# A change to a kernel

A Trainium2 kernel in raw Bass. Each change is traced through the code before it is run; then its result is given, and at the end why.

## The inputs

From the reference program:

~~~python
kernel_name = 'mk_adaln_ffn_d2_seqx_r8_ae1ce8'
~~~

The reference program's inputs, by name, type and shape:

~~~text
x: float32 [64, 32, 512]
cond_128: float32 [64, 128]
fside_S_0: float32 [32]
L0_cond_W0: float32 [128, 128]
L0_cond_b0: float32 [128]
L0_cond_W1: float32 [128, 128]
L0_cond_b1: float32 [128]
L0_cond_W2: float32 [128, 8]
L0_cond_b2: float32 [8]
L0_cond_weight: float32 [8, 32, 32, 1]
L0_cond_bias_k: float32 [8, 32]
L0_ffn_gate_q: int32 [1376, 512]
L0_ffn_gate_scale: float32 [1376]
L0_ffn_gate_A: float32 [512, 32]
L0_ffn_gate_B: float32 [32, 1376]
L0_ffn_up_q: int32 [1376, 512]
L0_ffn_up_scale: float32 [1376]
L0_ffn_up_A: float32 [512, 32]
L0_ffn_up_B: float32 [32, 1376]
L0_ffn_down_q: int32 [512, 1376]
L0_ffn_down_scale: float32 [512]
L0_ffn_down_A: float32 [1376, 32]
L0_ffn_down_B: float32 [32, 512]
L1_cond_weight: float32 [32, 8, 9]
L1_cond_c_weight: float32 [32, 128]
L1_ffn_weight: float32 [512, 512]
~~~

## The kernel

This version passes the check below. Parts that the changes do not touch are left out, as marked.

~~~python
from contextlib import ExitStack
from concourse import mybir
F32 = mybir.dt.float32
F32R = mybir.dt.float32r
BF16 = mybir.dt.bfloat16
I32 = mybir.dt.int32
ACT = mybir.ActivationFunctionType
ALU = mybir.AluOpType
AX_X = mybir.AxisListType.X
P = 128
B, S, H = 64, 32, 512
TOKENS = B * S
I = 1376
R = 32
EXPERTS = 8
TAPS, PAD = 9, 4
CONV_GROUPS = 4
Q_ZERO, Q_STEP, LR_SCALE = 7.5, 0.005, 0.02
FP8_MAX, AMAX_MIN = 448.0, 1e-12
HC = H // P
IC = -(-I // P)
GROUPS = TOKENS // P
GB = P // S
TILE = 512
TILES = TOKENS // TILE
TG = TILE // P
PHASES = H // P
SHIFTS = 3
Q = 2 * GB
# ... lines 30 to 37 stand in the diff
XMAX, WMAX = PHASES * GROUPS, PHASES * GROUPS + 2
W_SPREAD = 5
W_EACH = 3
W_STEPS = 4
ROUND_SCALE, ROUND_MIN = 2.0 ** 20, 1.5 * 2.0 ** 14
COND_WIDTHS = (B, P, P, EXPERTS, 1, 1, EXPERTS)
COND_AT = tuple(sum(COND_WIDTHS[:n]) for n in range(len(COND_WIDTHS)))
COND_COLS = sum(COND_WIDTHS)
OB = P // S
def width(ic):
# ... lines 48 to 54 stand in the diff
        def sem(name):
            return ctx.enter_context(nc.semaphore(name))
        ps = ctx.enter_context(nc.psum_tensor("ps", [P, 8, 512], F32))
        x_nat = sb("x_nat", [P, GROUPS, H], F32)
        conv_wt = sb("conv_wt", [P, SHIFTS, 2, P], F32R)
        ctx_rhs = sb("ctx_rhs", [P, GB, S], F32R)
        ctx_pick = sb("ctx_pick", [P, GROUPS], F32R)
        stage = sb("stage", [P, 2, H], F32R)
        diag = sb("diag", [P, P], F32)
        ident = sb("ident", [P, P], F32)
        ones = sb("ones", [P, P], F32)
        y_buf = sb("y_buf", [P, 2, H], F32)
        small = sb("small", [P, 9], F32)
        amax = sb("amax", [P, WMAX + HC], F32)
        x1_hi = sb("x1_hi", [P, HC, TILE], F32R)
        x1_lo = sb("x1_lo", [P, HC, TILE], F32R)
        down_w = sb("down_w", [P, IC, H], F32R)
        gate_b4 = sb("gate_b4", [P, I], F32R)
        up_b4 = sb("up_b4", [P, I], F32R)
        down_b4 = sb("down_b4", [P, H], F32R)
        lr_a_w = sb("lr_a_w", [P, HC, 2, 2, R], F32R)
        down_a_w = sb("down_a_w", [P, IC, 2, R], F32R)
        down_sb = sb("down_sb", [P, H], F32)
        agg_b = sb("agg_b", [P, TOKENS], F32)
        mix = sb("mix", [P, GROUPS, P], F32)
        a_buf = sb("a_buf", [P, 2, TILE], F32)
        b_buf = sb("b_buf", [P, 2, TILE], F32)
        sel = sb("sel", [P, P], F32R)
# ... lines 83 to 88 left out
        up_w = sb("up_w", [P, HC * I], F32R, phase1)
        h_hi = sb("h_hi", [P, IC, TILE], F32R, phase1)
        h_lo = sb("h_lo", [P, IC, TILE], F32R, phase1)
        phase1.close()
        early = ExitStack()
        pad_gate = sb("pad_gate", [P, 2 * HC * I], F32, early)
        cond_in_sb = sb("cond_in_sb", [P, COND_COLS], F32, early)
        h0 = sb("h0", [P, B], F32, early)
        h1 = sb("h1", [P, B], F32, early)
        logits = sb("logits", [B, EXPERTS], F32, early)
# ... lines 99 to 114 stand in the diff
        stage_up_b = sb("stage_up_b", [P, I], F32, early)
        stage_down_b = sb("stage_down_b", [P, H], F32, early)
        stage_down_a = sb("stage_down_a", [P, IC, R], F32, early)
        stage_conv = sb("stage_conv", [P, SHIFTS, P], F32, early)
        early.close()
        cond_sb, w0_sb, w1_sb, w2_sb, b0_sb, b1_sb, b2_sb = (
            cond_in_sb[0:rows, COND_AT[n]:COND_AT[n] + COND_WIDTHS[n]]
            for n, rows in enumerate((P, P, P, P, P, P, B)))
# ... lines 123 to 133 left out
        xt = [t[:] for t in xt_own] + [
            t[:].rearrange("p c t -> p (c t)")[:, 0:Q * (P + 2)].rearrange("p (q n) -> p q n", q=Q)
            for t in (x1_hi, x1_lo)]
# ... lines 137 to 139 left out
        ffn_f = mix[:].rearrange("p g q -> p (g q)")
        ffn_q = agg_b[:, 0:TOKENS // 2].bitcast(BF16)
        w_abs16 = agg_b[:, TOKENS // 2:TOKENS // 2 + H // 2].bitcast(BF16)
        w_m16 = agg_b[:, TOKENS // 2 + H // 2:TOKENS // 2 + H].bitcast(BF16)
# ... lines 144 to 149 stand in the diff
        scale_in = sem("scale_in")
        down_in = sem("down_in")
        conv_in = sem("conv_in")
        q_in = [sem(f"q_in{n}") for n in range(RING)]
        ffn_in = sem("ffn_in")
        out_done = [sem(f"out_done{n}") for n in range(2)]
        const_set = sem("const_set")
        mix_zero = sem("mix_zero")
        h0_mm, h0_act = sem("h0_mm"), sem("h0_act")
        h1_mm, h1_act = sem("h1_mm"), sem("h1_act")
        logit_mm = sem("logit_mm")
        soft = sem("soft")
# ... lines 162 to 171 stand in the diff
        scale_ready = sem("scale_ready")
        lra_hi, lra_ready = sem("lra_hi"), sem("lra_ready")
        lrb_hi, lrb_ready = sem("lrb_hi"), sem("lrb_ready")
        down_hi, down_ready = sem("down_hi"), sem("down_ready")
        conv_hi, conv_ready = sem("conv_hi"), sem("conv_ready")
        cond_mm = sem("cond_mm")
        xs_ready = sem("xs_ready")
        x1_hi_ready, x1_lo_ready = sem("x1_hi_ready"), sem("x1_lo_ready")
        p_mm, p_hi_ready, p_lo_ready = sem("p_mm"), sem("p_hi_ready"), sem("p_lo_ready")
        sel_mm, t4_hi_ready, t4_lo_ready = sem("sel_mm"), sem("t4_hi_ready"), sem("t4_lo_ready")
        q_mm, l_mm = sem("q_mm"), sem("l_mm")
        ag_ready, au_ready = sem("ag_ready"), sem("au_ready")
# ... lines 184 to 211 left out
        def slot_width(n):
            kind, ic = slots[n]
# ... lines 214 to 216 left out
        def slot_dram(n):
            kind, ic = slots[n]
            a = {"gate": gate_q, "up": up_q, "down": down_q}[kind]
            return a[:, H * ic:H * ic + slot_width(n)]
        def slot_weights(n):
            kind, ic = slots[n]
            w = {"gate": gate_w[:], "up": up_w[:], "down": down_w[:].rearrange("p c n -> p (c n)")}[kind]
            return w[:, H * ic:H * ic + slot_width(n)]
        def bank(ic, n):
            return 4 * (ic % 2) + n
        split_buf = [a_buf[:, 1, :], b_buf[:, 1, :], a_buf[:, 0, :], b_buf[:, 0, :]]
        pa = [h_hi[:, IC - 2, :], h_lo[:, IC - 2, :]]
        high_rows, low_rows = (slice(0, 64), slice(64, P)), (slice(64, P), slice(0, 64))
        t4 = [h_hi[:, IC - 1, :], h_lo[:, IC - 1, :]]
        steps = [(sum(STEPS[:n]), k) for n, k in enumerate(STEPS)]
        def by_chunk(ap, k):
            return ap[:, 0:k * H].rearrange("p (c q) -> p c q", c=HC)
        def conv_out(g, part):
            banks = ps[:, 2 * (g % 2):2 * (g % 2) + 2, :].rearrange("p k (b m n) -> p (k b) m n", b=2, m=2)
            return banks[:, :, part, :]
        def plain(ap):
# ... lines 238 to 253 stand in the diff
            sp.dma_start(cond_in_sb[:], cond_pack).then_inc(cond_in, 16)
# ... lines 255 to 273 stand in the diff
                load_slot(n)
            sp.dma_start(down_sb[:], down_s).then_inc(down_in, 16)
            sp.dma_start(stage_down_a[:].rearrange("p c r -> p (c r)"), down_a).then_inc(down_in, 16)
            sp.dma_start(stage_down_b[:], down_b).then_inc(down_in, 16)
            sp.dma_start(stage_conv[:].rearrange("p s n -> p (s n)"), conv_w).then_inc(conv_in, 16)
# ... lines 279 to 285 stand in the diff
                load_slot(n)
            sp.wait_ge(q_ready, 3 * IC)
            for t in range(2, TILES):
                sp.dma_start(x_nat[:, t * TG:(t + 1) * TG, :], x_tile(x, t)).then_inc(x_in[t], 16)
            def store(g):
                sp.wait_ge(stage_hi_ready, g + 1)
                sp.wait_ge(stage_lo_ready, g + 1)
                sp.dma_start(turned[g].rearrange("m p h -> p m h"), plain(stage[:])).then_inc(stored, 16)
            def load(g):
                sp.wait_ge(stored, 16 * (g + 1))
                if g < XT:
                    sp.wait_ge(q_mm, 2 * TILES * IC)
                    sp.wait_ge(xt_zero, XT)
                else:
                    sp.wait_ge(conv_mm, g - XT + 1)
# ... lines 301 to 303 left out
            for g in range((TILES - 1) * TG):
                if g == (TILES - 1) * TG - 1:
                    sp.wait_ge(cond_mm, TILES * HC)
                    sp.dma_start(ffn_f, ffn_w).then_inc(ffn_in, 16)
# ... lines 308 to 317 left out
            for n, (g, k) in enumerate(steps):
                sp.wait_ge(o_ready, n + 1)
                sp.dma_start(out[g * P:(g + k) * P, :].rearrange("(k p) h -> p k h", p=P),
                             o_buf[:, n % 2, 0:k * H].rearrange("p (k h) -> p k h", k=k)).then_inc(out_done[n % 2], 16)
            for n in range(2):
                sp.wait_ge(out_done[n], 16 * len(range(n, len(steps), 2)))
        @block.tensor
        def _(pe):
            mm = nc.tensor.matmul
# ... lines 327 to 329 left out
            pe.wait_ge(const_set, 1)
            keep_clock(WARM[0])
            pe.wait_ge(cond_in, 16)
            mm(ps[:, 0, 0:B], w0_sb, cond_sb, start=True, stop=True).then_inc(h0_mm, 1)
            keep_clock(WARM[1])
            pe.wait_ge(h0_act, 1)
            mm(ps[:, 1, 0:B], w1_sb, h0[:], start=True, stop=True).then_inc(h1_mm, 1)
            keep_clock(WARM[2])
            pe.wait_ge(h1_act, 1)
# ... lines 339 to 362 stand in the diff
                pe.wait_ge(pd_hi_ready, t + 1)
                pe.wait_ge(pd_lo_ready, t + 1)
                mm(ps[:, 7, :], sel[:], pd[:], start=True, stop=True).then_inc(seld_mm, 1)
            def down_low_rank(t, j):
# ... lines 367 to 369 left out
                mm(ps[:, 6 + j % 2, :], t4d[:, j * P:(j + 1) * P], down_b4[:],
                   start=True, stop=True).then_inc(down_l_mm, 1)
            def down(t, j):
                if j == 0:
                    pe.wait_ge(u_ready, t * IC + IC - 1)
                    if t == 0:
                        pe.wait_ge(down_ready, 1)
                if j >= 2:
                    pe.wait_ge(y_ready, t * TG + j - 1)
                for ic in range(IC):
# ... lines 380 to 388 left out
                    for part in (h_hi, h_lo):
                        first, end = ic == 0 and part is h_hi, ic == IC - 1 and part is h_lo
                        if j == 0:
                            low = mm(ps[0:2 * R, 6, :], down_a_w[0:k, ic].rearrange("p m r -> p (m r)"),
                                     part[0:k, ic, :], start=first, stop=end)
                        last = mm(ps[:, 4 + j % 2, :], part[0:k, ic, j * P:(j + 1) * P], down_w[0:k, ic, :],
                                  start=first, stop=end)
                if j == 0:
                    low.then_inc(pd_mm, 1)
# ... lines 398 to 413 stand in the diff
                   start=True, stop=True).then_inc(l_mm, 1)
            def spread(diagonal, to, mm_sem):
                pe.wait_ge(diagonal, 1)
                mm(ps[:, to, 0:P], ones[:], diag[:], start=True, stop=True).then_inc(mm_sem, 1)
            def convolve(g):
                pe.wait_ge(xt_in[g % XT], 16 * (g // XT + 1))
                if g == 0:
                    pe.wait_ge(conv_ready, 1)
                    pe.wait_ge(ctx_ready, 2)
                    pe.wait_ge(u_ready, TILES * IC)
                if g >= 2:
                    pe.wait_ge(z_ready, g - 1)
                for b in range(GB):
# ... lines 427 to 432 left out
                    if b % 2 == 1:
                        last = mm(bank_out[:, :, 0:P].rearrange("p b (f o) -> p b f o", f=PHASES),
                                  ctx_pick[:, g:g + 1].to_broadcast([P, P]),
                                  ctx_rhs[:, b - 1:b + 1].unsqueeze(2).to_broadcast([P, 2, PHASES, S]),
                                  start=False, stop=True)
                last.then_inc(conv_mm, 1)
            keep_clock(WARM[4])
            pe.wait_ge(mix_ready, 2)
# ... lines 441 to 470 stand in the diff
                    pe.wait_ge(y_ready, t * TG)
# ... lines 472 to 486 stand in the diff
                for ic in range(2, IC):
                    for m in range(2):
# ... lines 489 to 501 stand in the diff
                            convolve(CONV_FROM[j] + n)
            spread(x_diag, 6, x_row_mm)
            pe.wait_ge(wq_step, W_STEPS * HC)
            for n, (g, k) in enumerate(steps):
# ... lines 506 to 508 left out
                for j in range(k):
                    for c in range(HC):
                        last = mm(ps[:, 2 * (n % 2) + j, :], by_chunk(q_fp8[:, n % 2], k)[:, c, j * P:(j + 1) * P],
                                  ffn_q[:, c * H:(c + 1) * H], start=c == 0, stop=c == HC - 1)
                last.then_inc(ffn_mm, 1)
# ... lines 514 to 557 stand in the diff
                    activation(t4[m], ps[:, bank(1, 2 * m + 1), :], copy).then_inc(t4_hi_ready, 1)
            def convolution_high():
                act.wait_ge(conv_in, 4 * 16)
                activation(conv_wt[:, :, 0, :], stage_conv[:], copy).then_inc(conv_hi, 1)
                activation(ctx_pick[:], stage_mask[:, GB:], copy).then_inc(ctx_ready, 1)
                act.wait_ge(ctx_full, 1)
                activation(ctx_rhs[:].rearrange("p b o -> p (b o)"), y_buf[:, 1, 0:P], copy).then_inc(ctx_hi, 1)
            def down_parts_high(t):
                act.wait_ge(pd_mm, t + 1)
                activation(pd[0:2 * R, :], ps[0:2 * R, 6, :], copy, scale=LR_SCALE).then_inc(pd_hi_ready, 1)
            def down_high(t):
                act.wait_ge(seld_mm, t + 1)
                activation(t4d[:], ps[:, 7, :], copy).then_inc(t4d_hi_ready, 1)
            def h_high(t, ic):
# ... lines 572 to 574 left out
                activation(h_hi[0:k, ic, :], a_buf[0:k, ic % 2, :], copy).then_inc(h_hi_ready, 1)
            def stage_high(g):
# ... lines 577 to 579 left out
                activation(stage[:, 0, :], x_nat[:, g, :], copy).then_inc(stage_hi_ready, 1)
            def conv_low(g):
                act.wait_ge(conv_mm, g + 1)
                if g == 0:
                    act.wait_ge(h_ready, TILES * IC)
                if g >= 2:
                    act.wait_ge(z_ready, g - 1)
                activation(conv_part[:, g % 2, :].rearrange("p (b n) -> p b n", b=GB), conv_out(g, 1),
                           copy).then_inc(part_out, 1)
            for t in range(TILES):
                if t > 0:
                    x_a_high(t)
                else:
                    act.wait_ge(scale_ready, 2)
# ... lines 594 to 601 stand in the diff
                    activation(a_buf[0:k, ic % 2, :], ps[0:k, bank(ic, 0), :], copy,
                               scale=gate_sc[0:k, ic:ic + 1]).then_inc(ag_ready, 1)
# ... lines 604 to 611 stand in the diff
                        stage_high(t * TG - 1)
                    if ic == 1 and t == 0:
                        convolution_high()
                    act.wait_ge(g_ready, n + 1)
                    activation(a_buf[0:k, ic % 2, :], a_buf[0:k, ic % 2, :], ACT.Silu).then_inc(silu_ready, 1)
                    if t == TILES - 1 and W_SPREAD <= ic < W_SPREAD + HC:
                        c = ic - W_SPREAD
                        if c == 0:
                            act.wait_ge(w_steps, 5)
                        else:
                            act.wait_ge(wq_step, (c - 1) * W_STEPS + 1)
# ... lines 623 to 626 left out
                for j in range(TG):
                    if j == 0 and t < TILES - 1:
# ... lines 629 to 633 left out
                    if t == TILES - 1:
                        first, end = CONV_FROM[j], CONV_FROM[j] + CONV_AFTER[j]
# ... lines 636 to 640 left out
                        stage_high(t * TG + j)
                        for g in range(first + before, end):
# ... lines 643 to 646 left out
                    act.wait_ge(m_ready, n - 1)
                activation(by_chunk(v16[:, n % 2], k), t_t[:, :, g * P:(g + k) * P], ACT.Abs,
                           scale=x_round).then_inc(v_ready, 1)
# ... lines 650 to 664 stand in the diff
                                        ALU.subtract).then_inc(stage_lo_ready, 1)
            for t in range(TILES):
                for ic in range(IC):
                    n = t * IC + ic
                    k = width(ic)
# ... lines 670 to 675 stand in the diff
                    n = t * TG + j
                    pool.wait_ge(y_ready, n + 1)
                    nc.gpsimd.tensor_tensor(x_nat[:, n, :], y_buf[:, j % 2, :], x_nat[:, n, :],
                                            ALU.add).then_inc(x2_ready, 1)
                    if j < TG - 1:
                        stage_low(n)
            for n, (g, k) in enumerate(steps):
# ... lines 683 to 687 left out
                nc.gpsimd.tensor_tensor(q_raw[:, n % 2, 0:k * H], v_plus[:, n % 2, 0:k * H], m16[:, n % 2, 0:k * H],
                                        ALU.subtract).then_inc(q_raw_ready, 1)
        @block.vector
        def _(dve):
            v = nc.vector
            v.memset(ones[:], 1.0).then_inc(const_set, 1)
            dve.wait_ge(cond_in, 16)
            dve.wait_ge(logit_mm, 1)
            v.tensor_tensor(logits[:], ps[0:B, 2, 0:EXPERTS], b2_sb, ALU.add).then_inc(soft, 1)
            dve.wait_ge(soft, 1)
            v.tensor_reduce(stat[:, 0:1], logits[:], AX_X, ALU.max, negate=True).then_inc(soft, 1)
            dve.wait_ge(exp_done, 1)
            v.reciprocal(stat[:, 2:3], stat[:, 1:2]).then_inc(soft, 1)
            dve.wait_ge(soft, 3)
            v.tensor_scalar(att[:], probs[:], stat[:, 2:3], None, ALU.mult).then_inc(soft, 1)
            dve.wait_ge(att_tr, 1)
# ... lines 704 to 714 stand in the diff
                v.tensor_scalar(slot_weights(n), slot(n), Q_ZERO, None, ALU.subtract).then_inc(q_ready, 1)
            def split_mixed(t):
                for c in range(HC):
# ... lines 718 to 723 stand in the diff
            def split_low(t, c):
                dve.wait_ge(x1_hi_ready, t * HC + c + 1)
                v.tensor_tensor(x1_lo[:, c, :], split_buf[c], plain(x1_hi[:, c, :]),
                                ALU.subtract).then_inc(x1_lo_ready, 1)
            def x_a_low(t):
                for m in range(2):
# ... lines 730 to 762 stand in the diff
                                ALU.subtract).then_inc(conv_ready, 1)
                dve.wait_ge(ctx_hi, 1)
                low = ctx_rhs[B:P].rearrange("p b o -> p (b o)")
                v.tensor_tensor(low, y_buf[B:P, 1, 0:P], plain(low), ALU.subtract).then_inc(ctx_ready, 1)
            def down_scaled(t, j):
                n = t * TG + j
# ... lines 769 to 771 left out
                v.tensor_tensor(y_buf[:, j % 2, :], ps[:, 4 + j % 2, :], down_sb[:], ALU.mult).then_inc(yq_ready, 1)
            def down_parts_low(t):
                dve.wait_ge(pd_hi_ready, t + 1)
                v.scalar_tensor_tensor(pd[2 * R:P, :], ps[0:2 * R, 6, :], LR_SCALE, plain(pd[0:2 * R, :]), ALU.mult,
                                       ALU.subtract).then_inc(pd_lo_ready, 1)
            def down_low(t):
                dve.wait_ge(t4d_hi_ready, t + 1)
                v.tensor_tensor(t4d[64:P, :], ps[64:P, 7, :], plain(t4d[64:P, :]), ALU.subtract).then_inc(
                    t4d_lo_ready, 1)
            def down_sum(t, j):
# ... lines 782 to 784 left out
                v.tensor_tensor(y_buf[:, j % 2, :], ps[:, 6 + j % 2, :], y_buf[:, j % 2, :],
                                ALU.add).then_inc(y_ready, 1)
# ... lines 787 to 811 left out
            def round_weight(n):
# ... lines 813 to 821 left out
                elif n % W_STEPS == 2:
                    v.tensor_tensor(w_m16, w_plus, w_m16, ALU.subtract).then_inc(wq_step, 1)
# ... lines 824 to 826 left out
            def conv_sum(g):
                dve.wait_ge(part_out, g + 1)
                if g == 0:
                    dve.wait_ge(q_mm, 2 * TILES * IC)
                v.tensor_tensor(t_t[:, :, g * P:(g + 1) * P].rearrange("p f (b o) -> p b f o", b=GB),
                                conv_out(g, 0).rearrange("p b (f o) -> p b f o", f=PHASES),
                                conv_part[:, g % 2, :].rearrange("p (b f o) -> p b f o", b=GB, f=PHASES),
                                ALU.add).then_inc(z_ready, 1)
# ... lines 835 to 837 left out
            for t in range(TILES):
                if t > 0:
                    x_a_low(t)
                for m in range(2):
                    dve.wait_ge(t4_hi_ready, 2 * t + m + 1)
                    v.tensor_tensor(t4[m][64:P], ps[64:P, bank(1, 2 * m + 1), :], plain(t4[m][64:P]),
                                    ALU.subtract).then_inc(t4_lo_ready, 1)
                for ic in range(IC):
                    n = t * IC + ic
                    k = width(ic)
# ... lines 848 to 859 stand in the diff
                    dve.wait_ge(au_ready, n + 1)
                    dve.wait_ge(l_mm, 2 * n + 2)
                    v.tensor_tensor(b, ps[0:k, bank(ic, 3), :], b, ALU.add).then_inc(u_ready, 1)
                    dve.wait_ge(silu_ready, n + 1)
                    dve.wait_ge(u_ready, n + 1)
                    v.tensor_tensor(a, a, b, ALU.mult).then_inc(h_ready, 1)
                    if t == TILES - 1:
# ... lines 867 to 872 left out
                            weight_scale()
                        if ic >= W_SPREAD:
                            first = W_EACH * (ic - W_SPREAD)
# ... lines 876 to 882 stand in the diff
                    for n in range(XT):
                        for at in (0, P + 1):
                            last = v.memset(plain(xt[n][:, :, at:at + 1]), 0.0)
                        last.then_inc(xt_zero, 1)
                down_parts_low(t)
# ... lines 888 to 893 stand in the diff
                        down_low(t)
                    down_sum(t, j)
                    if j == 2 and t + 1 < TILES:
                        split_mixed(t + 1)
                    if t == TILES - 1 and 0 < j < TG - 1:
                        for n in range(CONV_AFTER[j]):
                            conv_sum(CONV_FROM[j] + n)
            n = GROUPS - 1
            dve.wait_ge(y_ready, n + 1)
            v.tensor_tensor(x_nat[:, n, :], y_buf[:, n % 2, :], x_nat[:, n, :], ALU.add).then_inc(x2_ready, 1)
            dve.wait_ge(stage_hi_ready, n + 1)
            v.tensor_tensor(stage[:, 1, :], x_nat[:, n, :], plain(stage[:, 0, :]),
                            ALU.subtract).then_inc(stage_lo_ready, 1)
            for g in range(CONV_FROM[-1], GROUPS):
                conv_sum(g)
            dve.wait_ge(amax_ready, GROUPS)
# ... lines 910 to 912 left out
            v.tensor_scalar(x_round, x_inv, FP8_MAX, ROUND_SCALE, ALU.mult,
                            ALU.mult).then_inc(x_scale_ready, 1)
            v.tensor_scalar(x_scale, x_inv, FP8_MAX, None, ALU.mult).then_inc(x_scale_ready, 1)
            v.tensor_scalar(out_scale, x_max, 1.0 / FP8_MAX, None, ALU.mult).then_inc(x_scale_ready, 1)
# ... lines 917 to 919 left out
            def subtract(n, k):
# ... lines 921 to 964 left out
def kernel(x, cond_128, fside_S_0, L0_cond_W0, L0_cond_b0, L0_cond_W1, L0_cond_b1, L0_cond_W2, L0_cond_b2,
# ... lines 966 to 999 left out
    batch_mask = np.concatenate([row % GB == np.arange(GB), row // GB == np.arange(GROUPS)],
                                axis=1).astype(np.float32)
    sel = (np.arange(P)[:, None] % R == np.arange(P)[None, :] % R).astype(np.float32)
    arrays = {
# ... lines 1004 to 1013 left out
        "ffn_w": a(L1_ffn_weight)[order][:, order].reshape(HC, P, H).transpose(1, 0, 2).reshape(P, -1),
        "batch_mask": batch_mask, "ident": np.eye(P, dtype=np.float32), "sel": sel,
    }
    arrays = {f"in_{k}": np.ascontiguousarray(v) for k, v in arrays.items()}
    nc = bacc.Bacc("TRN2", target_bir_lowering=False, num_devices=1, dynamic_dma_scratch_size=1024)
    aps = [nc.dram_tensor(k, v.shape, mybir.dt.from_np(v.dtype), kind="ExternalInput").ap()
# ... lines 1020 to 1026 stand in the diff
    return result.reshape(B, S, H)
~~~

## The check

Each version is built for the chip and then run in the instruction-level simulator with its race detector on. The run must end, and the outputs must be finite and agree with the reference within bounds. A version can fail by a data race, a semaphore race, a deadlock, NaN or inf, wrong values, a read of memory that it has not written, or a refusal by the build. The simulator fills memory that was never written with NaN and refuses most reads of bytes that still belong to an earlier tile.

## Change 1, to the kernel above

~~~diff
--- before.py
+++ after.py
@@ -30,8 +30,10 @@
 CG = S // CONV_GROUPS
 STEPS = (1,) + (2,) * (GROUPS // 2 - 1) + (1,)
 RING = 8
-WARM = (5, 4, 1, 7, 4)
-BIAS_BANK = (4, 5, 7, 6)
+WARM = (5, 2, 1, 6, 2)
+MIX_BANK, BIAS_BANK = 5, 4
+FIRST_BANK = (6, 3, 7, MIX_BANK)
+EARLY = 6
 XT = 4
 CONV_AFTER = (3, 3, 2, 8)
 CONV_FROM = tuple(sum(CONV_AFTER[:j]) for j in range(TG))
@@ -48,7 +50,7 @@
     return min(P, I - ic * P)
 def build(nc, x, cond_pack, cond_w, bias_k, gate_q, up_q, gate_s, up_s,
           lr_a, gate_b, up_b, down_q, down_s, down_a, down_b, conv_w, ctx_w, fside, ffn_w,
-          batch_mask, ident_in, sel_in, turned, out):
+          batch_mask, ident_in, sel_in, turned, bias_row, out):
     with ExitStack() as ctx:
         def sb(name, shape, dt, stack=ctx):
             return stack.enter_context(nc.sbuf_tensor(name, shape, dt))
@@ -99,16 +101,16 @@
         probs = sb("probs", [B, EXPERTS], F32, early)
         att = sb("att", [B, EXPERTS], F32, early)
         att_t = sb("att_t", [EXPERTS, B], F32, early)
-        stat = sb("stat", [B, 4], F32, early)
+        stat = sb("stat", [B, 6], F32, early)
         bias_k_sb = sb("bias_k_sb", [EXPERTS, S], F32, early)
         cond_w_sb = sb("cond_w_sb", [EXPERTS, S // OB, P], F32, early)
-        att_bias = sb("att_bias", [EXPERTS, B, S], F32, early)
+        att_bias = sb("att_bias", [EXPERTS, TILE // S, S], F32, early)
         stage_lr_a = sb("stage_lr_a", [P, HC, 2, R], F32, early)
         stage_sel = sb("stage_sel", [P, P], F32, early)
         stage_mask = sb("stage_mask", [P, GB + GROUPS], F32, early)
         stage_side = sb("stage_side", [P, S], F32, early)
         stage_ctx_w = sb("stage_ctx_w", [P, S], F32, early)
-        used = 4 * (COND_COLS + 2 * B + 3 * EXPERTS + B + 4 + S + S // OB * P + B * S + HC * 2 * R + P
+        used = 4 * (COND_COLS + 2 * B + 3 * EXPERTS + B + 6 + S + S // OB * P + TILE + HC * 2 * R + P
                     + GB + GROUPS + S + S)
         pad_h = sb("pad_h", [P, (4 * IC * TILE - used) // 4 + 32], F32, early)
         stage_gate_b = sb("stage_gate_b", [P, I], F32, early)
@@ -144,6 +146,7 @@
         w_plus = agg_b[:, TOKENS // 2 + H:TOKENS // 2 + 2 * H]
         cond_in = sem("cond_in")
         mixw_in = sem("mixw_in")
+        sel_w_in = sem("sel_w_in")
         x_in = [sem(f"x_in{t}") for t in range(TILES)]
         lr_in = sem("lr_in")
         lrb_in = [sem(f"lrb_in{m}") for m in range(2)]
@@ -162,10 +165,10 @@
         exp_done = sem("exp_done")
         att_tr = sem("att_tr")
         att_ready = sem("att_ready")
-        att_rest = sem("att_rest")
         mix_mm = sem("mix_mm")
-        mix_ready = sem("mix_ready")
+        mix_ready, mix_saved, mix_rest = sem("mix_ready"), sem("mix_saved"), sem("mix_rest")
         aggb_mm, aggb_ready = sem("aggb_mm"), sem("aggb_ready")
+        row_mm, row_ready, row_stored, row_in = sem("row_mm"), sem("row_ready"), sem("row_stored"), sem("row_in")
         ctx_mm, ctx_sum, ctx_full = sem("ctx_mm"), sem("ctx_sum"), sem("ctx_full")
         ctx_hi, ctx_ready = sem("ctx_hi"), sem("ctx_ready")
         q_ready = sem("q_ready")
@@ -238,16 +241,12 @@
             return ap.bitcast(F32)
         def x_tile(dram, t):
             return dram[t * TILE:(t + 1) * TILE, :].rearrange("(g p) h -> p g h", p=P)
-        def expert_bias(engine, b0, b1):
-            return engine.tensor_tensor(
-                att_bias[:, b0:b1], att_t[:, b0:b1].unsqueeze(2).to_broadcast([EXPERTS, b1 - b0, S]),
-                bias_k_sb[:].unsqueeze(1).to_broadcast([EXPERTS, b1 - b0, S]), ALU.mult)
-        def spread_mix(copy, q, args):
-            for b in range(GB):
-                src = ps[q * S:(q + 1) * S, 5, :].rearrange("p (o g b) -> p b g o", g=GROUPS, b=GB)[:, b]
-                dst = mix[b * S:(b + 1) * S, :, b * S:(b + 1) * S].rearrange("p g (o q) -> p q g o", q=OB)[:, q]
-                last = copy(dst, src, *args)
-            return last
+        def mix_cells(src, q, b, g0, g1):
+            cells = src[q * S:(q + 1) * S, :].rearrange("p (o g b) -> p b g o", g=GROUPS, b=GB)[:, b, g0:g1]
+            blocks = mix[b * S:(b + 1) * S, g0:g1, b * S:(b + 1) * S].rearrange("p g (o q) -> p q g o", q=OB)[:, q]
+            return blocks, cells
+        mix_kept = plain(stage[:, 0, :])
+        row_sb = y_buf[0:B, 1, P:P + S]
         block = ctx.enter_context(nc.Block())
         @block.sync
         def _(sp):
@@ -255,19 +254,18 @@
             sp.dma_start(cond_w_sb[:].rearrange("k o p -> k (o p)"), cond_w).then_inc(mixw_in, 16)
             sp.dma_start(bias_k_sb[:], bias_k).then_inc(mixw_in, 16)
             sp.dma_start(ident[:], ident_in).then_inc(lr_in, 16)
-            sp.dma_start(stage_sel[:], sel_in).then_inc(lr_in, 16)
             sp.dma_start(stage_lr_a[:].rearrange("p c m r -> p (c m r)"), lr_a).then_inc(lr_in, 16)
-            sp.dma_start(x_nat[:, 0:TG, :], x_tile(x, 0)).then_inc(x_in[0], 16)
             def load_slot(n):
                 if n >= RING:
                     sp.wait_ge(q_ready, n - RING + 1)
                 sp.dma_start(slot(n), slot_dram(n)).then_inc(q_in[n % RING], 16)
+            load_slot(0)
+            sp.dma_start(x_nat[:, 0:TG, :], x_tile(x, 0)).then_inc(x_in[0], 16)
+            for n in range(1, 4):
+                load_slot(n)
             sp.dma_start(stage_gate_b[:], gate_b).then_inc(lrb_in[0], 16)
-            for n in range(2):
-                load_slot(n)
             sp.dma_start(stage_up_b[:], up_b).then_inc(lrb_in[1], 16)
-            for n in range(2, 4):
-                load_slot(n)
+            sp.dma_start(stage_sel[:], sel_in).then_inc(sel_w_in, 16)
             sp.dma_start(gate_sc[:], gate_s).then_inc(scale_in, 16)
             sp.dma_start(up_sc[:], up_s).then_inc(scale_in, 16)
             for n in range(4, RING):
@@ -279,7 +277,14 @@
             sp.dma_start(stage_mask[:], batch_mask).then_inc(conv_in, 16)
             sp.dma_start(stage_side[:], fside).then_inc(conv_in, 16)
             sp.dma_start(stage_ctx_w[:], ctx_w).then_inc(conv_in, 16)
-            for n in range(RING, 2 * IC):
+            sp.wait_ge(row_ready, 1)
+            sp.dma_start(bias_row, row_sb).then_inc(row_stored, 16)
+            for n in range(RING, RING + 3):
+                load_slot(n)
+            sp.wait_ge(row_stored, 16)
+            sp.dma_start(agg_b[:, TILE:], bias_row.rearrange("b o -> (b o)")[TILE:].partition_broadcast(P)
+                         ).then_inc(row_in, 16)
+            for n in range(RING + 3, 2 * IC):
                 load_slot(n)
             sp.dma_start(x_nat[:, TG:2 * TG, :], x_tile(x, 1)).then_inc(x_in[1], 16)
             for n in range(2 * IC, 3 * IC):
@@ -339,24 +344,25 @@
             mm(ps[0:B, 2, 0:EXPERTS], h1[:], w2_sb, start=True, stop=True).then_inc(logit_mm, 1)
             keep_clock(WARM[3])
             pe.wait_ge(soft, 4)
-            pe.wait_ge(lr_in, 3 * 16)
+            pe.wait_ge(lr_in, 2 * 16)
             nc.tensor.transpose(ps[0:EXPERTS, 3, 0:B], att[:], ident[0:B, 0:B]).then_inc(att_tr, 1)
             pe.wait_ge(att_ready, 1)
             pe.wait_ge(mixw_in, 2 * 16)
             for o in range(S // OB):
-                last = mm(ps[:, 5, o * B:(o + 1) * B], cond_w_sb[:, o, :], att_t[:], start=True, stop=True)
+                last = mm(ps[:, MIX_BANK, o * B:(o + 1) * B], cond_w_sb[:, o, :], att_t[:], start=True, stop=True)
             last.then_inc(mix_mm, 1)
-            def mixed_bias(t):
-                mm(ps[:, BIAS_BANK[t], :], ones[0:EXPERTS, :],
-                   att_bias[:].rearrange("k b s -> k (b s)")[:, t * TILE:(t + 1) * TILE],
-                   start=True, stop=True).then_inc(aggb_mm, 1)
             pe.wait_ge(att_ready, 2)
-            mixed_bias(0)
+            mm(ps[:, BIAS_BANK, :], ones[0:EXPERTS, :], att_bias[:].rearrange("k b s -> k (b s)"),
+               start=True, stop=True).then_inc(aggb_mm, 1)
+            mm(ps[0:B, 2, 0:S], att_t[:], bias_k_sb[:], start=True, stop=True).then_inc(row_mm, 1)
             def condition(t):
                 pe.wait_ge(x_in[t], 16)
                 for c in range(HC):
+                    to = FIRST_BANK[c] if t == 0 else c
+                    if to == MIX_BANK:
+                        pe.wait_ge(mix_saved, 1)
                     for g in range(t * TG, (t + 1) * TG):
-                        last = mm(ps[:, c, (g % TG) * P:(g % TG + 1) * P], x_nat[:, g, c * P:(c + 1) * P],
+                        last = mm(ps[:, to, (g % TG) * P:(g % TG + 1) * P], x_nat[:, g, c * P:(c + 1) * P],
                                   mix[:, g, :], start=True, stop=True)
                     last.then_inc(cond_mm, 1)
             def down_repeat(t):
@@ -398,16 +404,19 @@
                 last.then_inc(down_mm, 1)
                 if j > 0:
                     down_low_rank(t, j)
-            def quantised(t, ic, m):
-                if t == 0:
+            def quantised_chunk(t, ic, m, c):
+                if t == 0 and c == 0:
                     pe.wait_ge(q_ready, 2 * ic + m + 1)
                 w = (gate_w, up_w)[m]
                 k = width(ic)
+                for part in (x1_hi, x1_lo):
+                    last = mm(ps[0:k, bank(ic, 2 * m), :], w[:, H * ic + c * k:H * ic + (c + 1) * k],
+                              part[:, c, :], start=c == 0 and part is x1_hi, stop=c == HC - 1 and part is x1_lo)
+                if c == HC - 1:
+                    last.then_inc(q_mm, 1)
+            def quantised(t, ic, m):
                 for c in range(HC):
-                    for part in (x1_hi, x1_lo):
-                        last = mm(ps[0:k, bank(ic, 2 * m), :], w[:, H * ic + c * k:H * ic + (c + 1) * k],
-                                  part[:, c, :], start=c == 0 and part is x1_hi, stop=c == HC - 1 and part is x1_lo)
-                last.then_inc(q_mm, 1)
+                    quantised_chunk(t, ic, m, c)
             def low_rank(t, ic, m):
                 w = (gate_b4, up_b4)[m]
                 mm(ps[0:width(ic), bank(ic, 2 * m + 1), :], w[:, ic * P:ic * P + width(ic)], t4[m],
@@ -441,30 +450,33 @@
             condition(0)
             def context():
                 pe.wait_ge(conv_in, 4 * 16)
-                pe.wait_ge(aggb_ready, 1)
                 for m in range(2):
-                    last = mm(ps[m * B:(m + 1) * B, 4, 0:S], cond_sb, stage_ctx_w[:], start=True, stop=True)
+                    last = mm(ps[m * B:(m + 1) * B, 3, 0:S], cond_sb, stage_ctx_w[:], start=True, stop=True)
                 last.then_inc(ctx_mm, 1)
-                pe.wait_ge(aggb_ready, 3)
             for t in range(TILES):
                 if t == 0:
                     pe.wait_ge(lra_ready, 1)
+                    pe.wait_ge(aggb_ready, 1)
+                    pe.wait_ge(row_ready, 1)
                 for c in range(HC):
-                    if t == 0 and c > 0:
-                        if c == 1:
-                            pe.wait_ge(att_rest, 1)
-                        mixed_bias(c)
                     pe.wait_ge(x1_hi_ready, t * HC + c + 1)
                     pe.wait_ge(x1_lo_ready, t * HC + c + 1)
                     for part in (x1_hi, x1_lo):
                         last = mm(ps[:, bank(0, 1), :], lr_a_w[:, c].rearrange("p m v r -> p (m v r)"),
                                   part[:, c, :], start=c == 0 and part is x1_hi,
                                   stop=c == HC - 1 and part is x1_lo)
-                last.then_inc(p_mm, 1)
-                quantised(t, 0, 0)
-                quantised(t, 0, 1)
+                    if c == HC - 1:
+                        last.then_inc(p_mm, 1)
+                    if t == 0:
+                        quantised_chunk(0, 0, 0, c)
+                        quantised_chunk(0, 0, 1, c)
+                        quantised_chunk(0, 1, 0, c)
                 if t == 0:
+                    quantised(0, 1, 1)
                     context()
+                else:
+                    quantised(t, 0, 0)
+                    quantised(t, 0, 1)
                 pe.wait_ge(p_hi_ready, 2 * (t + 1))
                 pe.wait_ge(p_lo_ready, 2 * (t + 1))
                 if t > 0:
@@ -472,15 +484,16 @@
                 for m in range(2):
                     mm(ps[:, bank(1, 2 * m + 1), :], sel[:], pa[m], start=True, stop=True).then_inc(sel_mm, 1)
                 if t == 0:
+                    pe.wait_ge(ag_ready, 1)
+                    quantised(0, 2, 0)
                     pe.wait_ge(lrb_ready, 2)
                 for m in range(2):
-                    if t == 0 and m == 0:
-                        pe.wait_ge(ctx_sum, 1)
-                    if t == 0 and m == 1:
-                        pe.wait_ge(aggb_ready, TILES)
-                    quantised(t, 1, m)
+                    if t > 0:
+                        quantised(t, 1, m)
                     pe.wait_ge(t4_hi_ready, 2 * t + m + 1)
                     pe.wait_ge(t4_lo_ready, 2 * t + m + 1)
+                    if t == 0 and m == 1:
+                        pe.wait_ge(ctx_sum, 1)
                     low_rank(t, 0, m)
                 low_rank(t, 1, 0)
                 low_rank(t, 1, 1)
@@ -489,13 +502,16 @@
                         pe.wait_ge((g_ready, u_ready)[m], t * IC + ic - 1)
                         if t == TILES - 1 and ic == W_SPREAD and m == 0:
                             spread(w_diag, bank(ic, 1), w_row_mm)
-                        quantised(t, ic, m)
+                        if t > 0 or ic > 2 or m > 0:
+                            quantised(t, ic, m)
                         if t == TILES - 1 and ic == W_SPREAD and m == 0:
                             pe.wait_ge(w_steps, 1)
                         low_rank(t, ic, m)
                 for j in range(TG):
                     down(t, j)
                     if t + 1 < TILES and j == TG - 2:
+                        if t == 0:
+                            pe.wait_ge(mix_rest, OB * GB)
                         condition(t + 1)
                     if t == TILES - 1:
                         for n in range(CONV_AFTER[j]):
@@ -514,44 +530,56 @@
         @block.scalar
         def _(act):
             copy, activation = ACT.Copy, nc.scalar.activation
+            def load_table(n, func):
+                activation(stat[:, 3 + n:4 + n], ones[0:B, 0:1], func)
+            act.wait_ge(const_set, 1)
+            load_table(0, ACT.Gelu)
             act.wait_ge(cond_in, 16)
             act.wait_ge(h0_mm, 1)
             activation(h0[:], ps[:, 0, 0:B], ACT.Gelu, bias=b0_sb).then_inc(h0_act, 1)
             act.wait_ge(h1_mm, 1)
             activation(h1[:], ps[:, 1, 0:B], ACT.Gelu, bias=b1_sb).then_inc(h1_act, 1)
+            load_table(1, ACT.Exp)
             act.wait_ge(soft, 2)
             activation(probs[:], logits[:], ACT.Exp, bias=stat[:, 0:1], accum_out=stat[:, 1:2]).then_inc(exp_done, 1)
-            act.wait_ge(lr_in, 3 * 16)
-            activation(sel[:], stage_sel[:], copy)
+            load_table(2, ACT.Silu)
+            act.wait_ge(lr_in, 2 * 16)
             activation(lr_a_w[:, :, :, 0, :], stage_lr_a[:], copy).then_inc(lra_hi, 1)
             act.wait_ge(mix_mm, 1)
             act.wait_ge(mix_zero, 1)
             for q in range(2, OB):
-                last = spread_mix(activation, q, (copy,))
+                for b in range(GB):
+                    last = activation(*mix_cells(ps[:, MIX_BANK, :], q, b, 0, TG), copy)
             last.then_inc(mix_ready, 1)
+            def split_high(t, c):
+                act.wait_ge(xs_ready, t * HC + c + 1)
+                activation(x1_hi[:, c, :], split_buf[c], copy).then_inc(x1_hi_ready, 1)
             def split_mixed(t):
                 for c in range(HC):
-                    act.wait_ge(xs_ready, t * HC + c + 1)
-                    activation(x1_hi[:, c, :], split_buf[c], copy).then_inc(x1_hi_ready, 1)
-            def keep_bias(t):
-                act.wait_ge(aggb_mm, t + 1)
-                activation(agg_b[:, t * TILE:(t + 1) * TILE], ps[:, BIAS_BANK[t], :], copy).then_inc(aggb_ready, 1)
+                    split_high(t, c)
+            def low_rank_high(m):
+                act.wait_ge(lrb_in[m], 16)
+                activation((gate_b4, up_b4)[m][:], (stage_gate_b, stage_up_b)[m][:], copy).then_inc(lrb_hi, 1)
             def x_a_high(t):
                 act.wait_ge(p_mm, t + 1)
                 for m, rows in enumerate(high_rows):
                     activation(pa[m][rows], ps[rows, bank(0, 1), :], copy, scale=LR_SCALE).then_inc(p_hi_ready, 1)
-            keep_bias(0)
-            act.wait_ge(lrb_in[0], 16)
-            activation(gate_b4[:], stage_gate_b[:], copy).then_inc(lrb_hi, 1)
-            split_mixed(0)
-            act.wait_ge(lrb_in[1], 16)
-            activation(up_b4[:], stage_up_b[:], copy).then_inc(lrb_hi, 1)
+            act.wait_ge(aggb_mm, 1)
+            activation(agg_b[:, 0:TILE], ps[:, BIAS_BANK, :], copy).then_inc(aggb_ready, 1)
+            activation(mix_kept, ps[:, MIX_BANK, :], copy).then_inc(mix_saved, 1)
+            split_high(0, 0)
+            split_high(0, 1)
+            low_rank_high(0)
+            split_high(0, 2)
+            split_high(0, 3)
+            low_rank_high(1)
+            act.wait_ge(sel_w_in, 16)
+            activation(sel[:], stage_sel[:], copy)
             x_a_high(0)
-            act.wait_ge(down_in, 3 * 16)
-            activation(down_a_w[:, :, 0, :], stage_down_a[:], copy).then_inc(down_hi, 1)
-            activation(down_b4[:], stage_down_b[:], copy).then_inc(down_hi, 1)
-            for t in range(1, TILES):
-                keep_bias(t)
+            def down_weights_high():
+                act.wait_ge(down_in, 3 * 16)
+                activation(down_a_w[:, :, 0, :], stage_down_a[:], copy).then_inc(down_hi, 1)
+                activation(down_b4[:], stage_down_b[:], copy).then_inc(down_hi, 1)
             def repeated_high(t):
                 for m in range(2):
                     act.wait_ge(sel_mm, 2 * t + m + 1)
@@ -594,8 +622,6 @@
                 for ic in range(IC):
                     n = t * IC + ic
                     k = width(ic)
-                    if n == 0:
-                        repeated_high(t)
                     act.wait_ge(q_mm, 2 * n + 1)
                     if ic >= 2:
                         act.wait_ge(h_lo_ready, n - 1)
@@ -604,8 +630,10 @@
                     act.wait_ge(q_mm, 2 * n + 2)
                     activation(b_buf[0:k, ic % 2, :], ps[0:k, bank(ic, 2), :], copy,
                                scale=up_sc[0:k, ic:ic + 1]).then_inc(au_ready, 1)
-                    if ic == 0 and t > 0:
+                    if ic == 0:
                         repeated_high(t)
+                    if n == 0:
+                        down_weights_high()
                     if ic >= 1:
                         h_high(t, ic - 1)
                     if ic == 3 and t > 0:
@@ -650,15 +678,16 @@
         @block.gpsimd
         def _(pool):
             nc.gpsimd.memset(mix[:], 0.0).then_inc(mix_zero, 1)
-            pool.wait_ge(att_ready, 1)
-            pool.wait_ge(mixw_in, 2 * 16)
-            expert_bias(nc.gpsimd, TILE // S, B).then_inc(att_rest, 1)
+            pool.wait_ge(x1_lo_ready, HC)
             for m, (w, st) in enumerate(((gate_b4, stage_gate_b), (up_b4, stage_up_b))):
                 pool.wait_ge(lrb_hi, m + 1)
                 for q in (1, 3):
                     rows = slice(q * S, (q + 1) * S)
                     last = nc.gpsimd.tensor_tensor(w[rows, :], st[rows, :], plain(w[rows, :]), ALU.subtract)
                 last.then_inc(lrb_ready, 1)
+            def spread_rest(q, b):
+                pool.wait_ge(mix_saved, 1)
+                nc.gpsimd.tensor_copy(*mix_cells(mix_kept, q, b, TG, GROUPS)).then_inc(mix_rest, 1)
             def stage_low(g):
                 pool.wait_ge(stage_hi_ready, g + 1)
                 nc.gpsimd.tensor_tensor(stage[:, 1, :], x_nat[:, g, :], plain(stage[:, 0, :]),
@@ -670,6 +699,9 @@
                     pool.wait_ge(h_hi_ready, n + 1)
                     nc.gpsimd.tensor_tensor(h_lo[0:k, ic, :], a_buf[0:k, ic % 2, :], plain(h_hi[0:k, ic, :]),
                                             ALU.subtract).then_inc(h_lo_ready, 1)
+                    if t == 0 and 2 <= ic < 2 + OB:
+                        for b in range(GB):
+                            spread_rest(ic - 2, b)
                     if ic == 3 and t > 0:
                         stage_low(t * TG - 1)
                 for j in range(TG if t + 1 < TILES else TG - 1):
@@ -704,11 +736,18 @@
             v.tensor_copy(att_t[:], ps[0:EXPERTS, 3, 0:B]).then_inc(att_ready, 1)
             dve.wait_ge(att_ready, 1)
             dve.wait_ge(mixw_in, 2 * 16)
-            expert_bias(v, 0, TILE // S).then_inc(att_ready, 1)
+            first = TILE // S
+            v.tensor_tensor(att_bias[:], att_t[:, 0:first].unsqueeze(2).to_broadcast([EXPERTS, first, S]),
+                            bias_k_sb[:].unsqueeze(1).to_broadcast([EXPERTS, first, S]),
+                            ALU.mult).then_inc(att_ready, 1)
+            dve.wait_ge(lra_hi, 1)
+            v.tensor_tensor(lr_a_w[:, :, :, 1, :], stage_lr_a[:], plain(lr_a_w[:, :, :, 0, :]),
+                            ALU.subtract).then_inc(lra_ready, 1)
             dve.wait_ge(mix_mm, 1)
             dve.wait_ge(mix_zero, 1)
             for q in range(2):
-                last = spread_mix(v.tensor_copy, q, ())
+                for b in range(GB):
+                    last = v.tensor_copy(*mix_cells(ps[:, MIX_BANK, :], q, b, 0, TG))
             last.then_inc(mix_ready, 1)
             def convert(n):
                 dve.wait_ge(q_in[n % RING], 16 * (n // RING + 1))
@@ -718,6 +757,8 @@
                     dve.wait_ge(cond_mm, t * HC + c + 1)
                     v.tensor_tensor(split_buf[c], ps[:, c, :], agg_b[:, t * TILE:(t + 1) * TILE],
                                     ALU.add).then_inc(xs_ready, 1)
+                    if c == 0 and t == 0:
+                        convert(2)
                     if c > 0:
                         split_low(t, c - 1)
                 split_low(t, HC - 1)
@@ -730,33 +771,33 @@
                     dve.wait_ge(p_hi_ready, 2 * t + m + 1)
                     v.scalar_tensor_tensor(pa[m][low_rows[m]], ps[high_rows[m], bank(0, 1), :], LR_SCALE,
                                            plain(pa[m][high_rows[m]]), ALU.mult, ALU.subtract).then_inc(p_lo_ready, 1)
-            dve.wait_ge(lra_hi, 1)
-            v.tensor_tensor(lr_a_w[:, :, :, 1, :], stage_lr_a[:], plain(lr_a_w[:, :, :, 0, :]),
-                            ALU.subtract).then_inc(lra_ready, 1)
+            dve.wait_ge(row_mm, 1)
+            v.tensor_copy(row_sb, ps[0:B, 2, 0:S]).then_inc(row_ready, 1)
             convert(0)
             convert(1)
             dve.wait_ge(aggb_ready, 1)
             split_mixed(0)
+            for n in range(3, EARLY):
+                convert(n)
             dve.wait_ge(scale_in, 2 * 16)
             v.tensor_scalar(gate_sc[:], gate_sc[:], Q_STEP, None, ALU.mult).then_inc(scale_ready, 1)
             v.tensor_scalar(up_sc[:], up_sc[:], Q_STEP, None, ALU.mult).then_inc(scale_ready, 1)
             x_a_low(0)
-            convert(2)
-            convert(3)
-            dve.wait_ge(down_hi, 2)
-            v.tensor_tensor(down_a_w[:, :, 1, :], stage_down_a[:], plain(down_a_w[:, :, 0, :]), ALU.subtract)
-            for q in (1, 3):
-                rows = slice(q * S, (q + 1) * S)
-                v.tensor_tensor(down_b4[rows, :], stage_down_b[rows, :], plain(down_b4[rows, :]), ALU.subtract)
-            dve.wait_ge(down_in, 3 * 16)
-            v.tensor_scalar(down_sb[:], down_sb[:], Q_STEP, None, ALU.mult).then_inc(down_ready, 1)
             dve.wait_ge(conv_in, 4 * 16)
             dve.wait_ge(ctx_mm, 1)
-            v.tensor_tensor(y_buf[:, 0, 0:S], ps[:, 4, 0:S], stage_side[:], ALU.add).then_inc(ctx_sum, 1)
+            v.tensor_tensor(y_buf[:, 0, 0:S], ps[:, 3, 0:S], stage_side[:], ALU.add).then_inc(ctx_sum, 1)
             dve.wait_ge(ctx_sum, 1)
             v.tensor_tensor(y_buf[:, 1, 0:P].rearrange("p (b o) -> p b o", b=GB),
                             y_buf[:, 0, 0:S].unsqueeze(1).to_broadcast([P, GB, S]),
                             stage_mask[:, 0:GB].unsqueeze(2).to_broadcast([P, GB, S]), ALU.mult).then_inc(ctx_full, 1)
+            def down_weights_low():
+                dve.wait_ge(down_hi, 2)
+                v.tensor_tensor(down_a_w[:, :, 1, :], stage_down_a[:], plain(down_a_w[:, :, 0, :]), ALU.subtract)
+                for q in (1, 3):
+                    rows = slice(q * S, (q + 1) * S)
+                    v.tensor_tensor(down_b4[rows, :], stage_down_b[rows, :], plain(down_b4[rows, :]), ALU.subtract)
+                dve.wait_ge(down_in, 3 * 16)
+                v.tensor_scalar(down_sb[:], down_sb[:], Q_STEP, None, ALU.mult).then_inc(down_ready, 1)
             def convolution_low():
                 dve.wait_ge(conv_hi, 1)
                 v.tensor_tensor(conv_wt[:, :, 1, :], stage_conv[:], plain(conv_wt[:, :, 0, :]),
@@ -848,12 +889,11 @@
                     a, b = a_buf[0:k, ic % 2, :], b_buf[0:k, ic % 2, :]
                     if t == 0 and ic == 2:
                         convolution_low()
+                    if t == 0 and ic == 1:
+                        down_weights_low()
                     if t == 0:
-                        for later in range(2 * ic + 4, min(2 * ic + 6, 2 * IC)):
+                        for later in range(EARLY + 2 * ic, EARLY + 2 * ic + 2):
                             convert(later)
-                        if 2 * ic + 4 >= 2 * IC:
-                            for later in range(2 * IC + 2 * (ic - IC + 2), 2 * IC + 2 * (ic - IC + 3)):
-                                convert(later)
                     dve.wait_ge(ag_ready, n + 1)
                     dve.wait_ge(l_mm, 2 * n + 1)
                     v.tensor_tensor(a, ps[0:k, bank(ic, 1), :], a, ALU.add).then_inc(g_ready, 1)
@@ -876,7 +916,7 @@
                             for n in range(first, min(first + W_EACH, W_STEPS * HC)):
                                 round_weight(n)
                 if t == 0:
-                    for later in range(2 * IC + 4, 3 * IC):
+                    for later in range(EARLY + 2 * IC, 3 * IC):
                         convert(later)
                 if t == TILES - 1:
                     dve.wait_ge(q_mm, 2 * TILES * IC)
@@ -888,6 +928,8 @@
                 for j in range(TG):
                     down_scaled(t, j)
                     if j == 0:
+                        if t == 0:
+                            dve.wait_ge(row_in, 16)
                         if t == TILES - 1:
                             for n in range(CONV_AFTER[0]):
                                 conv_sum(n)
@@ -1020,7 +1062,8 @@
            for k, v in arrays.items()]
     out = nc.dram_tensor("out", (TOKENS, H), F32, kind="ExternalOutput").ap()
     turned = nc.dram_tensor("turned", (GROUPS, 2, P, H), F32, kind="Internal").ap()
-    build(nc, *aps, turned, out)
+    bias_row = nc.dram_tensor("bias_row", (B, S), F32, kind="Internal").ap()
+    build(nc, *aps, turned, bias_row, out)
     r = run_bass_kernel_spmd(nc, [arrays], core_ids=[0])
     result = np.empty((TOKENS, H), np.float32)
     result[:, order] = r.results[0]["out"]
~~~

### Trace

1. The diff in order.
- Constants: `WARM` shrinks; new `MIX_BANK=5`, `BIAS_BANK=4`, `FIRST_BANK=(6,3,7,5)`, `EARLY=6`.
- `bias_row` in DRAM; `stat` goes to 6 columns; `att_bias` shrinks to TILE columns; `used` follows.
- Semaphores: `att_rest` goes; `sel_w_in`, `mix_saved`, `mix_rest` and the four `row_*` come.
- Helpers `mix_cells`, `mix_kept` (stage half 0) and `row_sb` (y_buf half 1, columns 128..159).
- SP: load order, and the row round trip into `agg_b[:, TILE:]`.
- PE: mix in bank 5, bias in bank 4, row in bank 2, `condition(0)` into `FIRST_BANK`, chunked quantised matmuls, context in bank 3.
- ACT: table warm-ups, `mix_kept` copy, interleaved splits, later `down_weights_high`.
- Pool: `spread_rest`, and a wait on `x1_lo_ready`.
- DVE: `lr_a` low part earlier, row copy, `convert(2)` inside the split, `EARLY` conversions, `down_weights_low`, `row_in` wait.

2. Sizes: `att_bias` is 16×32 = 512 = TILE, matching `used`; `stat` 4→6 also matches. The early area shrinks in named data and the pad takes it up.

3. Row path. PE writes `ps[0:B, 2, 0:S]` after the bias matmul. DVE waits `row_mm` 1, copies and increments `row_ready`. SP waits for that, stores, waits `row_stored` 16, then broadcasts 1536 elements into columns 512..2047. DVE waits `row_in` 16 at t=0, j=0, before `split_mixed(1)` and before `down_scaled(0,1)` rewrites y_buf half 1. `ctx_full` writes columns 0..127 only, disjoint from `row_sb`. Closed by `dve.wait_ge(row_in, 16)`.

4. Conversions. IC = 11. DVE does 0,1,2, then 3..5, then pairs 6+2ic up to 27, then 28..32 from `EARLY + 2 * IC`. All 33 occur in order. `quantised_chunk(0,1,0,0)` is guarded by `q_ready` 3, met by `convert(2)`; that wait is reached only when `t == 0 and c == 0`. `quantised(0,1,1)` needs 4, from `convert(3)` after the split, which waits for nothing later on PE. No cycle here.

5. SP progress: `row_ready` precedes DVE's `convert(0)`, and slots 0..7 are already issued before SP waits for it. Slot 8 needs `q_ready` 1, which follows. Slots up to 10 need 3. No cycle.

6. `condition(0)`. The writer is `to = FIRST_BANK[c] if t == 0 else c`, so the chunks go c=0→6, c=1→3, c=2→7, c=3→5. Bank 5 still holds the mix, and PE waits `mix_saved` 1 before overwriting it; ACT's q=2,3 copies precede that save on its queue. DVE's q=0,1 copies finish under `mix_ready` 2, which PE waits for before `condition(0)`. Overwriting bank 5 is closed.

7. Who reads those banks? The DVE `split_mixed` hunk leaves this as context: `v.tensor_tensor(split_buf[c], ps[:, c, :], agg_b[:, t * TILE:(t + 1) * TILE], ALU.add)`. It has no `FIRST_BANK`. The hunk adds only the `convert(2)` lines. For t=0 the read banks are 0,1,2,3 while the written banks are 6,3,7,5. Is there some move between them? ACT copies bank 5 (mix) and bank 4 (bias) only, and no printed line moves 6 to 0. DVE adds bank 0 for chunk 0 after `cond_mm` 1, which was raised for bank 6.

8. What does bank 0 hold then? PE's only printed earlier write there is the h0 matmul into `ps[:, 0, 0:B]`, columns 0..63. `quantised_chunk(0,0,0,0)` writes bank 0 but waits `x1_hi_ready` 1, which needs this very read. Could the unseen `keep_clock` fill bank 0? `keep_clock(WARM[1])` runs between the h0 matmul and `pe.wait_ge(h0_act, 1)`, while ACT reads bank 0; PE writing there would collide with a VectorE/ScalarE access of the same bank, the error the Trainium skill's PSUM page describes, and the earlier version passed. So bank 0 is not its target on that evidence. Columns 64..511 are never written before DVE reads all 512.

9. Further chunks. c=1 reads bank 1, holding only h1 in columns 0..63, equally unwritten beyond. c=2 reads bank 2, and here PE is also loose: after `x1_lo_ready` 1, raised after the c=1 add, PE runs `quantised_chunk(0, 0, 1, 0)` into bank(0,2)=2. DVE's c=2 add has no wait against that, so a bank race is also open. c=3 reads bank 3, which holds chunk 1's product. All four chunks are wrong.

10. Remaining places. `mix_kept` is written by ACT before `split_high`; Pool reads it at ic 2..5 of t=0, waiting `mix_saved`; PE waits `mix_rest` 16 = OB·GB before `condition(1)`. The first `stage_high` comes in the t=0 j loop on ACT; its waits are left out and are not guessed at. Context writes bank 3 after `x1_hi_ready` 4, so DVE's read of bank 3 is over; `ctx_sum` precedes `low_rank(0,0,1)` on bank 3. `sel` is copied before `x_a_high(0)` on the same ACT queue, and PE's sel matmul waits `p_hi_ready` 2. `load_table` reads `ones` after `const_set`.

11. Ranking. The certain and earliest fault is DVE's first chunk add at t=0, which reads PSUM bank 0 columns that nothing wrote, since the result lies in bank 6. The bank 2 race comes later, at c=2. The forecast is failure by a read of never-written memory, with a NaN report as the nearest alternative form.

Verdict before the run: it reads memory that it has not written, or goes out of bounds (chance of passing: 3 in 100).

### Result

The version failed with a data race.

~~~text
PsumBankConflict: PSUM bank conflict (core 0): Activation READ(ps) and the earlier DVE READ(ps) both use PSUM bank 5, partitions 0-31, and nothing orders them: the earlier instruction is DVE instruction #12 and engine Activation is only synchronized with DVE instructions through #7.
Prior Instruction I-3303 : DVE TensorCopy out=[dt.float32@mix_set+196704:[[2048, 32], [128, 4], [4, 8]]] in=[dt.float32@ps_set+2563:[[4096, 32], [4, 4], [64, 8]]] 
Current Instruction I-2470 : ACT Activation out=[dt.float32@stage_set:[[1024, 128], [1, 512]]] in=[dt.float32@ps_set+2560:[[4096, 128], [1, 512]], 0, 1, 0] func=ActivationFunctionType.Copy  update:S[mix_saved]++1
~~~

## Trying a fix

The message pairs two reads of bank 5. DVE #12 is the `q` 0, `b` 3 copy of `mix_cells` (offset 2563, partitions 0-31); the ACT read is the new `mix_kept` copy of all 128 partitions. ACT's `aggb_mm` wait reaches DVE only through #7, the `att_bias` product. Then come #8, the `lr_a_w` low part, #9 to #12 for `q` 0 and #13 to #16 for `q` 1; only #16 raises `mix_ready`. Step 6 guarded PE's overwrite, not this read. ACT must wait for both `mix_ready` increments directly before the save, which also covers `q` 1. Apart from this message, steps 7 to 9 hold: at `t` 0 `split_mixed` reads banks 0 to 3 where `condition` wrote `FIRST_BANK`, so that read needs the same mapping.

~~~diff
--- before.py
+++ after.py
@@ -567,4 +567,5 @@
             act.wait_ge(aggb_mm, 1)
             activation(agg_b[:, 0:TILE], ps[:, BIAS_BANK, :], copy).then_inc(aggb_ready, 1)
+            act.wait_ge(mix_ready, 2)
             activation(mix_kept, ps[:, MIX_BANK, :], copy).then_inc(mix_saved, 1)
             split_high(0, 0)
@@ -756,5 +757,6 @@
                 for c in range(HC):
                     dve.wait_ge(cond_mm, t * HC + c + 1)
-                    v.tensor_tensor(split_buf[c], ps[:, c, :], agg_b[:, t * TILE:(t + 1) * TILE],
+                    v.tensor_tensor(split_buf[c], ps[:, FIRST_BANK[c] if t == 0 else c, :],
+                                    agg_b[:, t * TILE:(t + 1) * TILE],
                                     ALU.add).then_inc(xs_ready, 1)
                     if c == 0 and t == 0:
~~~

ACT's wait orders all eight DVE mix copies before the save. Those copies need only `mix_mm`, `mix_zero` and `lra_hi`, all raised without the save, so no cycle appears. The mapped reads take banks 6, 3, 7 and 5, each reused only after the x1 parts are ready. The remaining risk lies in left-out lines, chiefly the waits of `stage_high` over `mix_kept` and the slot storage. The printed order otherwise closes, so a pass is likelier than not. Chance of passing: 82 in 100.

The patched version failed with a data race.

~~~text
RaceCondition: Serialization hazard (Pool instruction with Q7 core 2 writing SBUF partitions 32-47 then Pool instruction with Q7 core 0 writing SBUF partitions 32-47): the earlier instruction is Pool instruction #13 and engine Pool is only synchronized with Pool instructions through #12 when the current instruction issues; two Q7 cores both reading, or both writing, the same 16 SBUF partitions at the same time can corrupt data and hang the Pool engine (seen on trn2 hardware). Make the Pool engine wait for the earlier instruction's completion before it issues the current one.
Earlier instruction:
I-3085 :  PL TensorTensor wait:S[h_hi_ready]>=3 out=[dt.float32r@h_lo_set+1024:[[5632, 128], [1, 512]]] in=[dt.float32@a_buf_set:[[1024, 128], [1, 512]], dt.float32@h_hi_set+1024:[[5632, 128], [1, 512]]] op=AluOpType.subtract  update:S[h_lo_ready]++1
Current instruction:
[cut]
~~~

### A second try, on top of the first

The first fault is gone; one it hid now shows. The earlier instruction, Pool #13, waits for `h_hi_ready` 3 and writes `h_lo_set+1024`: the `h_lo` subtraction of `ic` 2. Starting at partition 0, it puts Q7 core 2 on 32-47. The current instruction is cut, but core 0 writing 32-47 fits the next copy with `b` 1, where `mix_cells` starts its output at partition 32. Pool is synchronized only through #12, since `spread_rest` waits just for `mix_saved`. The call after `h_lo` set this off, and the next `h_lo` has the reverse conflict at `ic` 2 to 5. Each group needs `h_lo_ready` `n + 1` before it and its own `mix_rest` count after it. Inside and between groups, 32-partition operands starting at multiples of 32 keep each 16 partitions on one core.

~~~diff
--- before.py
+++ after.py
@@ -702,6 +702,8 @@
                                             ALU.subtract).then_inc(h_lo_ready, 1)
                     if t == 0 and 2 <= ic < 2 + OB:
+                        pool.wait_ge(h_lo_ready, n + 1)
                         for b in range(GB):
                             spread_rest(ic - 2, b)
+                        pool.wait_ge(mix_rest, (ic - 1) * GB)
                     if ic == 3 and t > 0:
                         stage_low(t * TG - 1)
~~~

The waits close both sides of each group: `h_lo_ready` reaches 3 to 6 before it, and `mix_rest` 4, 8, 12 and 16 after it. Pool raises both itself, earlier in its queue, so neither can deadlock, and later increments follow the waits. The `lrb_ready` subtractions are already tied to the first `h_lo` through PE's wait. What remains is a fault beyond this point, such as `stage_high` reusing `mix_kept` in left-out lines, so a pass is likely but not sure. Chance of passing: 83 in 100.

The patched version passed the check.

The run confirms that the race is gone and the patched version passes; it was not run on a chip. The patch cures the fault. It gives up the overlap of ACT's save with DVE's mix copies, and of neighbouring Pool subtractions and copies across cores. No run tested the `FIRST_BANK` hunk, or either Pool wait, alone. Both forecasts left the waits of `stage_high` open as left-out lines. No further place shows in the printed code.

## Why change 1 failed

Two rules decide the case. The Trainium skill's PSUM page says that two engines on one bank and quadrant at once collide, reads against reads included. Before the change ACT read only `q` = 2 and 3 of the mix and DVE only `q` = 0 and 1, so different quadrants kept them apart.

The second rule is in the second message: two Q7 cores must not both read, or both write, the same 16 partitions at once. The Trainium skill's GPSIMD page adds that consecutive Pool instructions are no barrier between cores. Before the change the mix was spread by ACT and DVE alone, so Pool had no copies whose operands start at another partition between its full-height `h_lo` subtractions.

A chip would be harmed where the accesses overlap: `PSUM_COLLISION` and wrong data for the first, and for the second corrupt data or a hung Pool engine. No chip run is shown.

The trace in hindsight. Step 6 went wrong. It wrote "ACT's q=2,3 copies precede that save on its queue. DVE's q=0,1 copies finish under `mix_ready` 2, which PE waits for", and closed only PE's overwrite of bank 5. It did not ask whether the save itself could sit beside DVE's copies.

Step 10 followed `mix_kept` and `mix_rest` from Pool to PE, but not the cores that neighbouring Pool instructions use. It so missed the second fault, which showed once the first was mended.

Step 11 ranked the faults wrongly: the mix copies stand before `split_mixed(0)` on DVE, and ACT's save stands right behind the `agg_b` copy whose `aggb_ready` DVE waits for before `split_mixed(0)`.

The mismatch of steps 7 to 9 is in the printed code: chunks go to `FIRST_BANK`, and DVE reads `ps[:, c, :]`. The first try changed that read, so the patched version has neither it nor the bank 2 race with PE. What it would have produced was not run. Step 8's claim that nothing else wrote bank 0 leaned on an inference about the left-out `keep_clock`.

To carry over. When a change adds a PSUM access on one engine, or widens one, check every bank and quadrant it newly covers for another engine's reads as well as writes, and follow the waits that order those two accesses rather than only those of the bank's next writer. When it adds Pool instructions with another start partition, check which Q7 core serves each 16 partitions in the Pool instructions before and after them.
